# A change to a kernel

A Trainium2 kernel in Tile. Each change is traced through the code before it is run; then its result is given, and at the end why.

## The inputs

From the reference program:

~~~python
kernel_name = 'mk_prb_d1_jaxref_r8_73d949'
_drawn_inputs = setup_inputs
def setup_inputs(seed: int=0):
    np.random.seed(seed)
    _w = jnp.asarray
    def _L0_attn_setup():
        import jax, jax.numpy as jnp
        import numpy as np
        from math import sqrt
        ROPE_BASE = 6000.0
        def _rope_tables(seq_len, rope_dim, dtype):
            inv_freq = 1.0 / ROPE_BASE ** (jnp.arange(0, rope_dim, 2, dtype=jnp.float32) / rope_dim)
            t = jnp.arange(seq_len, dtype=jnp.float32)
            freqs = jnp.outer(t, inv_freq)
            emb = jnp.concatenate([freqs, freqs], axis=-1)
            return (jnp.cos(emb).astype(dtype), jnp.sin(emb).astype(dtype))
        def _rotate_half(x):
            x1, x2 = jnp.split(x, 2, axis=-1)
            return jnp.concatenate([-x2, x1], axis=-1)
        key = jax.random.key(seed)
        k1, k2, k3 = jax.random.split(key, 3)
        B, S, D = (2, 256, 128)
        H, DK = (16, 64)
        x = jax.random.normal(k1, (B, S, D), dtype=jnp.float32)
        W_qkv = jax.random.normal(k2, (3, H, DK, D), dtype=jnp.float32) * 0.02
        W_o = jax.random.normal(k3, (D, H * DK), dtype=jnp.float32) * 0.02
        return {'x': x, 'W_qkv': W_qkv, 'W_o': W_o}
    _L0_attn_in = _L0_attn_setup()
    def _L0_ffn_setup():
        import jax, jax.numpy as jnp
        import numpy as np
        TOP_K = 2
        key = jax.random.key(seed)
        ks = jax.random.split(key, 5)
        B, T, D, F, E = (2, 256, 128, 512, 8)
        x = jax.random.normal(ks[0], (B, T, D), dtype=jnp.float32)
        router_w = jax.random.normal(ks[1], (D, E + 1), dtype=jnp.float32) * 0.02
        router_b = jax.random.normal(ks[2], (E + 1,), dtype=jnp.float32) * 0.02
        w1 = jax.random.normal(ks[3], (E, D, F), dtype=jnp.float32) * 0.02
        w2 = jax.random.normal(ks[4], (E, F, D), dtype=jnp.float32) * 0.02
        return {'x': x, 'router_w': router_w, 'router_b': router_b, 'w1': w1, 'w2': w2}
    _L0_ffn_in = _L0_ffn_setup()
    _d = {'L0_attn_x': _L0_attn_in['x'], 'L0_attn_W_qkv': _L0_attn_in['W_qkv'], 'L0_attn_W_o': _L0_attn_in['W_o'], 'L0_ffn_router_w': _L0_ffn_in['router_w'], 'L0_ffn_router_b': _L0_ffn_in['router_b'], 'L0_ffn_w1': _L0_ffn_in['w1'], 'L0_ffn_w2': _L0_ffn_in['w2']}
    _x0 = _d['L0_attn_x']
    _d['L0_attn_x'] = jax.random.normal(jax.random.fold_in(jax.random.key(seed), 1), (32, 256, 128), dtype=_x0.dtype)
    del _x0
    return _d
def setup_inputs(seed=0):
    import zlib
    import numpy as np
    out = dict(_drawn_inputs(seed))
    spreads = {}
    factors = {'L0_ffn_router_b': 4.64,
     'L0_ffn_w1': 5.693,
     'L0_ffn_w2': 5.602,
     'L0_attn_W_qkv': 2.808,
     'L0_attn_W_o': 2.831}
    for name, (base, spread) in spreads.items():
        noise = np.random.default_rng([zlib.crc32(name.encode()), seed]).standard_normal(out[name].shape)
        drawn = base * np.exp(spread * noise) if base else spread * noise
        out[name] = jnp.asarray(drawn.astype(out[name].dtype))
    for name, factor in factors.items():
        out[name] = (out[name] * factor).astype(out[name].dtype)
    return out
~~~

## The kernel

This version passes the check below.

~~~python
import math
from contextlib import ExitStack
import numpy as np
import concourse.bass as bass
import concourse.tile as tile
from concourse import mybir
from concourse.masks import make_identity
from concourse._compat import with_exitstack
F32 = mybir.dt.float32
F32R = mybir.dt.float32r
BF16 = mybir.dt.bfloat16
I32 = mybir.dt.int32
U32 = mybir.dt.uint32
AF = mybir.ActivationFunctionType
ALU = mybir.AluOpType
AX = mybir.AxisListType
PSUM = bass.MemoryType.PSUM
DRAM = bass.MemoryType.DRAM
P = 128
SEQ = 256
D = 128
H = 16
DK = 64
FF = 512
E = 8
E1 = 9
GT = 512
BLK = 512
BIG = 1.0e30
ROPE_BASE = 6000.0
def n_blocks(ntok):
    return 2 * ntok // BLK + E
@with_exitstack
def tile_attention_moe(
    ctx: ExitStack,
    tc: tile.TileContext,
    x: bass.AP,
    wqk: bass.AP,
    wv: bass.AP,
    wo: bass.AP,
    rw: bass.AP,
    rb: bass.AP,
    w1: bass.AP,
    w2: bass.AP,
    rope: bass.AP,
    mask: bass.AP,
    tri: bass.AP,
    iota: bass.AP,
    out: bass.AP,
):
    nc = tc.nc
    NB_, S_, D_ = x.shape
    NTOK = NB_ * S_
    NT = NTOK // P
    NG = NTOK // GT
    NBLK = n_blocks(NTOK)
    NSLOT = NBLK * BLK
    NJ = NTOK // BLK
    xf = x.rearrange("b s d -> (b s) d")
    of = out.rearrange("b s d -> (b s) d")
    def grp(ap, g):
        return ap[g * GT : (g + 1) * GT, :].rearrange("(n p) d -> p n d", p=P)
    dram = ctx.enter_context(tc.tile_pool(name="dram", bufs=1, space=DRAM))
    dr3 = ctx.enter_context(tc.tile_pool(name="dr3", bufs=3, space=DRAM))
    cp = ctx.enter_context(tc.tile_pool(name="cp", bufs=1))
    p1 = ctx.enter_context(tc.tile_pool(name="p1", bufs=1))
    p2 = ctx.enter_context(tc.tile_pool(name="p2", bufs=2))
    p3 = ctx.enter_context(tc.tile_pool(name="p3", bufs=3))
    p4 = ctx.enter_context(tc.tile_pool(name="p4", bufs=4))
    p6 = ctx.enter_context(tc.tile_pool(name="p6", bufs=6))
    psA = ctx.enter_context(tc.tile_pool(name="psA", bufs=2, space=PSUM))
    psS = ctx.enter_context(tc.tile_pool(name="psS", bufs=2, space=PSUM))
    psT = ctx.enter_context(tc.tile_pool(name="psT", bufs=2, space=PSUM))
    psO = ctx.enter_context(tc.tile_pool(name="psO", bufs=1, space=PSUM))
    psY = ctx.enter_context(tc.tile_pool(name="psY", bufs=1, space=PSUM))
    xnd = dram.tile([NTOK, D], F32, name="xnd")
    xnt = dram.tile([NG, P, 2, GT], F32, name="xnt")
    accd = dram.tile([NTOK, D], F32, name="accd")
    xg = dram.tile([NSLOT + NTOK, D], F32, name="xg")
    wsc = dram.tile([E * P, 4 * FF], F32, name="wsc")
    eps = cp.tile([P, 1], F32, name="eps")
    nc.vector.memset(eps, 1e-5)
    warm = cp.tile([P, 1], F32, name="warm")
    nc.scalar.activation(warm, eps, AF.Sqrt)
    ident = cp.tile([P, P], F32, name="ident")
    make_identity(nc, ident)
    rope_sb = cp.tile([P, 2, SEQ], F32, name="rope_sb")
    mask_sb = cp.tile([P, 384], F32, name="mask_sb")
    cosb = rope_sb[:, 0:1, :].to_broadcast([P, 2, SEQ])
    sinb = rope_sb[:, 1:2, :].to_broadcast([P, 2, SEQ])
    def split(hi, lo, src):
        nc.scalar.copy(hi, src)
        nc.vector.tensor_tensor(out=lo, in0=src, in1=hi.bitcast(F32), op=ALU.subtract)
    def mm3(ps, ah, al, bh, bl, first=True, last=True):
        nc.tensor.matmul(ps, ah, bh, start=first, stop=False)
        nc.tensor.matmul(ps, ah, bl, start=False, stop=False)
        nc.tensor.matmul(ps, al, bh, start=False, stop=last)
    NQK = 2 * 2 * 4 * P
    wqk_h = cp.tile([P, NQK], F32R, name="wqk_h")
    wqk_l = cp.tile([P, NQK], F32R, name="wqk_l")
    wv_h = cp.tile([P, H * DK], F32R, name="wv_h")
    wv_l = cp.tile([P, H * DK], F32R, name="wv_l")
    wo_h = cp.tile([P, 8, P], F32R, name="wo_h")
    wo_l = cp.tile([P, 8, P], F32R, name="wo_l")
    rw_hl = cp.tile([P, 2, 16], F32R, name="rw_hl")
    def load_split(hi, lo, src):
        n = src.shape[1]
        t = p2.tile([P, 1024], F32, tag="wt", name="wtmp")
        nc.sync.dma_start(t[:, :n], src)
        for c in range(0, n, 512):
            d = slice(c, min(n, c + 512))
            split(hi[:, d], lo[:, d], t[:, d])
    def wqk_half(hq):
        c = slice(hq * 1024, (hq + 1) * 1024)
        load_split(wqk_h[:, c], wqk_l[:, c], wqk[:, c])
    rwt = cp.tile([P, 16], F32, name="rwt")
    rbb = cp.tile([P, E1], F32, name="rbb")
    def weights_rest():
        nc.vector.memset(rwt, 0.0)
        nc.sync.dma_start(rwt[:, :E1], rw)
        split(rw_hl[:, 0], rw_hl[:, 1], rwt)
        nc.sync.dma_start(rbb, rb.partition_broadcast(P))
        load_split(wo_h.rearrange("p a b -> p (a b)"), wo_l.rearrange("p a b -> p (a b)"), wo)
    tri_sb = cp.tile([P, P], BF16, name="tri_sb")
    ones_sb = cp.tile([P, P], BF16, name="ones_sb")
    NIO = iota.shape[1]
    iota_sb = cp.tile([P, NIO], F32, name="iota_sb")
    def route_constants():
        trit = p2.tile([P, P], F32, tag="trit", name="trit", bufs=1)
        nc.sync.dma_start(trit, tri)
        nc.vector.tensor_copy(tri_sb, trit)
        nc.vector.memset(ones_sb, 1.0)
        nc.sync.dma_start(iota_sb, iota)
    io_e = iota_sb[:, 0:E1]
    io_blk = iota_sb[:, 16 : 16 + NBLK]
    io_thr = iota_sb[:, 16 + NBLK : 16 + NBLK + NJ]
    io_p = iota_sb[:, NIO - 1 : NIO]
    io_tri = iota_sb[:, NIO - 65 : NIO - 1]
    rstd = cp.tile([P, NT], F32, name="rstd")
    mv = cp.tile([P, NT, 2], F32, name="mv")
    def load_x(g):
        xt = p3.tile([P, 4, D], F32, tag="xt", name="xt")
        nc.sync.dma_start(xt, grp(xf, g))
        return xt
    def moments(g, xt, i0, i1):
        bs = [p4.tile([P, 6], F32, tag="bs", name="bs") for _ in range(i0, i1)]
        for i in range(i0, i1):
            nc.vector.bn_stats(out=bs[i - i0], in_=xt[:, i, :])
        for i in range(i0, i1):
            nc.vector.bn_aggr(out=mv[:, g * 4 + i, :], in_=bs[i - i0])
    def spread(g0, g1):
        sl = slice(g0 * 4, g1 * 4)
        nc.scalar.activation(rstd[:, sl], mv[:, sl, 1], AF.Sqrt, bias=eps)
        nc.vector.reciprocal(rstd[:, sl], rstd[:, sl])
    lg = cp.tile([P, NT, E1], F32, name="lg")
    FIRST, MIDDLE, TURN, LAST = range(4)
    later = {}
    now = [0]
    def after(n, point, f):
        later.setdefault((now[0] + n, point), []).append(f)
    def run(point):
        q = later.pop((now[0], point), [])
        if point == TURN and len(q) > 1:
            later.setdefault((now[0] + 1, point), [])[:0] = q[1:]
            q = q[:1]
        for f in q:
            f()
    def norm(g, xt, xn, i0, i1):
        for i in range(i0, i1):
            t = g * 4 + i
            nc.vector.tensor_scalar(
                out=xn[:, i, :], in0=xt[:, i, :], scalar1=mv[:, t, 0:1], scalar2=rstd[:, t : t + 1],
                op0=ALU.subtract, op1=ALU.mult,
            )
        if i1 == 4:
            nc.sync.dma_start(grp(xnd, g), xn)
    def new_xn():
        return p2.tile([P, 4, D], F32, tag="xn", name="xn")
    def turn_x(xn):
        ps = psA.tile([P, GT], F32, tag="psA", name="ps_xt")
        for i in range(4):
            nc.tensor.transpose(ps[:, i * P : (i + 1) * P], xn[:, i, :], ident)
        return ps
    def keep_x(g, ps):
        hl = p2.tile([P, 2, GT], F32R, tag="xhl", name="xhl")
        split(hl[:, 0, :], hl[:, 1, :], ps)
        nc.sync.dma_start(xnt[g], hl.bitcast(F32))
        return hl
    def logits(hl):
        pl = psA.tile([P, 4, 128], F32, tag="psA", name="ps_lg")
        for i in range(4):
            t = slice(i * P, (i + 1) * P)
            nc.tensor.matmul(pl[:, i, 0:32], hl[:, 0, t], rw_hl.rearrange("p a b -> p (a b)"), start=True, stop=False)
            nc.tensor.matmul(pl[:, i, 0:16], hl[:, 1, t], rw_hl[:, 0], start=False, stop=True)
        return pl
    def keep_logits(g, pl):
        dst = lg[:, g * 4 : g * 4 + 4, :]
        nc.vector.tensor_tensor(out=dst, in0=pl[:, :, 0:E1], in1=rbb.unsqueeze(1).to_broadcast([P, 4, E1]), op=ALU.add)
        nc.vector.tensor_tensor(out=dst, in0=pl[:, :, 16 : 16 + E1], in1=dst, op=ALU.add)
    rope_engine = [nc.gpsimd]
    def proj_steps(g, hq, ready=None):
        st = {}
        def load():
            hl = ready
            if hl is None:
                hl = p2.tile([P, 2, GT], F32R, tag="xhl2", name="xhl2")
                nc.sync.dma_start(hl.bitcast(F32), xnt[g])
            st["hl"] = hl
            st["dq"] = dr3.tile([8, DK, 2, GT], F32, tag="dq", name="dq")
            st["r1"] = p2.tile([P, 2, GT], F32, tag="r1", name="r1")
            st["r2"] = p2.tile([P, 2, GT], F32, tag="r2", name="r2")
            st["n"] = p1.tile([P, 2, 2, GT], F32, tag="nn", name="nn")
            st["qk"] = []
            st["v"] = p2.tile([P, 4, 8 * DK], F32, tag="v", name="v")
        def wcols(q, k):
            c = ((hq * 2 + q) * 4 + k) * P
            return wqk_h[:, c : c + P], wqk_l[:, c : c + P]
        def rot(q, k):
            hl = st["hl"]
            wh, wl = wcols(q, k)
            ps = psA.tile([P, 2, SEQ], F32, tag="psA", name="ps_x")
            mm3(ps, wh, wl, hl[:, 0, :], hl[:, 1, :])
            a = p2.tile([P, 2, SEQ], F32, tag=f"ma{k}", name="ma", bufs=1)
            b = p2.tile([P, 2, SEQ], F32, tag=f"mb{k}", name="mb", bufs=1)
            nc.vector.tensor_tensor(out=a, in0=ps, in1=cosb, op=ALU.mult)
            nc.vector.tensor_tensor(out=b, in0=ps, in1=sinb, op=ALU.mult)
            st["x", k] = (a, b)
            if k == 0:
                return
            (x1c, x1s), (x2c, x2s) = st["x", 0], st["x", 1]
            v = lambda t: t[:, q, :].rearrange("p (a b) -> p a b", a=2)
            eng = rope_engine[0]
            eng.tensor_tensor(out=v(st["r1"]), in0=x1c, in1=x2s, op=ALU.subtract)
            eng.tensor_tensor(out=v(st["r2"]), in0=x2c, in1=x1s, op=ALU.add)
            if q == 1:
                dv = st["dq"].rearrange("h r a b -> h r (a b)")
                f = lambda t: t.rearrange("p a b -> p (a b)")
                nc.sync.dma_start(dv[:, 0:16, :], f(st["r1"]))
                nc.sync.dma_start(dv[:, 16:32, :], f(st["r2"]))
        def keep(k):
            hl = st["hl"]
            for q in range(2):
                wh, wl = wcols(q, 2 + k)
                ps = psA.tile([P, GT], F32, tag="psA", name="ps_n")
                mm3(ps, wh, wl, hl[:, 0, :], hl[:, 1, :])
                nc.scalar.copy(st["n"][:, k, q, :], ps)
            dv = st["dq"].rearrange("h r a b -> h r (a b)")
            nc.sync.dma_start(dv[4 * k : 4 * k + 4, 32:64, :], st["n"][:, k].rearrange("p a b -> p (a b)"))
            src = st["dq"].rearrange("(j w) r a b -> (w r) j a b", w=2)
            for j in (2 * k, 2 * k + 1):
                qk = p6.tile([P, 2, GT], F32, tag="qk", name="qk")
                nc.sync.dma_start(qk, src[:, j])
                st["qk"].append(qk)
        def val(i):
            hl = st["hl"]
            ps = psA.tile([P, 8 * DK], F32, tag="psA", name="ps_v")
            c = slice(hq * 8 * DK, (hq + 1) * 8 * DK)
            t = slice(i * P, (i + 1) * P)
            mm3(ps, hl[:, 0, t], hl[:, 1, t], wv_h[:, c], wv_l[:, c])
            nc.scalar.copy(st["v"][:, i, :], ps)
        steps = [
            lambda: (load(), rot(0, 0)), lambda: rot(0, 1), lambda: (rot(1, 0), val(0)), lambda: (rot(1, 1), val(1)),
            lambda: keep(0), lambda: keep(1), lambda: val(2), lambda: val(3),
        ]
        st["parts"] = load, rot, keep, val
        return st, steps
    G_MIX = 11 * NG // 16
    mixed = {}
    ysum = {}
    class Step:
        pass
    def scores(p):
        qk, t0 = p.st["qk"][p.j], p.b * SEQ
        s = [psS.tile([P, 384], F32, tag="psS", name="ps_s") for _ in range(2)]
        for c in range(2):
            for w in range(2):
                r = slice(w * DK, (w + 1) * DK)
                o = s[w][:, 0:P] if c == 0 else s[w][:, P:384]
                nc.tensor.matmul(
                    o, qk[r, 0, t0 + c * P : t0 + (c + 1) * P], qk[r, 1, t0 : t0 + (c + 1) * P],
                    start=True, stop=True,
                )
        p.s = s
        p.nm = p4.tile([P, 4], F32, tag="nm", name="nm")
        p.sm = p4.tile([P, 4], F32, tag="sm", name="sm")
        p.pr = [p6.tile([P, 384], F32, tag="pr", name="pr") for _ in range(2)]
    COLS = (slice(0, P), slice(P, 384))
    def exps(p, c):
        q = COLS[c]
        for w in range(2):
            k = slice(2 * w + c, 2 * w + c + 1)
            s = p.s[w][:, q]
            nc.vector.tensor_tensor_reduce(
                out=s, in0=s, in1=mask_sb[:, q], scale=-0.125, scalar=3.0e38,
                op0=ALU.add, op1=ALU.min, accum_out=p.nm[:, k],
            )
            nc.scalar.activation(p.pr[w][:, q], s, AF.Exp, bias=p.nm[:, k], scale=-1.0, accum_out=p.sm[:, k])
    def normalise(p, w):
        if w == 0:
            p.rs = p4.tile([P, 4], F32, tag="rs", name="rs")
            nc.vector.reciprocal(p.rs, p.sm)
        for c in range(2):
            e = p.pr[w][:, COLS[c]]
            k = slice(2 * w + c, 2 * w + c + 1)
            nc.vector.tensor_scalar(out=e, in0=e, scalar1=p.rs[:, k], scalar2=None, op0=ALU.mult)
    def flip(p):
        p.pt = []
        for w in range(2):
            pt = psT.tile([P, 384], F32, tag="psT", name="ps_t")
            for c in range(3):
                nc.tensor.transpose(pt[:, c * P : (c + 1) * P], p.pr[w][:, c * P : (c + 1) * P], ident)
            p.pt.append(pt)
    def keep_flip(p):
        p.et = []
        for w in range(2):
            et = p4.tile([P, 384], F32, tag="et", name="et")
            nc.scalar.copy(et, p.pt[w])
            p.et.append(et)
    def mix_in(p):
        st, j, b, t0 = p.st, p.j, p.b, p.b * SEQ
        if b == 0:
            st["o"] = psO.tile([P, GT], F32, tag="psO", name="ps_o")
        p.po = po = st["o"]
        v = st["v"]
        for c in range(2):
            for w in range(2):
                et = p.et[w]
                oo = po[w * DK : (w + 1) * DK, t0 : t0 + SEQ]
                hc = (2 * j + w) * DK
                if c == 0:
                    nc.tensor.matmul(oo, v[:, 2 * b, hc : hc + DK], et[:, 0:SEQ], start=True, stop=False)
                else:
                    nc.tensor.matmul(oo[:, P:], v[:, 2 * b + 1, hc : hc + DK], et[:, SEQ:], start=False, stop=True)
    def keep_high(p):
        p.oh = p2.tile([P, GT], F32R, tag="oh", name="oh")
        nc.scalar.copy(p.oh, p.po)
    def keep_low(p):
        p.ol = p2.tile([P, GT], F32R, tag="ol", name="ol")
        nc.vector.tensor_tensor(out=p.ol, in0=p.po, in1=p.oh.bitcast(F32), op=ALU.subtract)
        after(1, MIDDLE, lambda: project(p.g, p.hq * 4 + p.j, p.oh, p.ol))
    def project(g, c, oh, ol):
        if c == 0:
            ysum[g] = psY.tile([P, GT], F32, tag="psY", name="ps_y")
        mm3(ysum[g], wo_h[:, c, :], wo_l[:, c, :], oh, ol, first=c == 0, last=c == 7)
        if c == 7:
            after(1, FIRST, lambda: keep_y(g))
    def keep_y(g):
        ys = p2.tile([P, GT], F32, tag="ys", name="ys")
        nc.scalar.copy(ys, ysum.pop(g))
        xt = mixed.pop(g) if g >= G_MIX else load_x(g)
        after(1, TURN, lambda: finish(g, ys, xt))
    def finish(g, ys, xt):
        ps = psA.tile([P, 4, P], F32, tag="psA", name="ps_at")
        for i in range(4):
            nc.tensor.transpose(ps[:, i, :], ys[:, i * P : (i + 1) * P], ident)
        def done():
            nc.vector.tensor_tensor(out=xt, in0=xt, in1=ps, op=ALU.add)
            nc.sync.dma_start(grp(of if g >= G_MIX else accd, g), xt)
        after(1, FIRST, done)
    gate = cp.tile([P, NT, 2], F32, name="gate")
    slot = cp.tile([P, 2, NT], I32, name="slot")
    bidx = cp.tile([P, NBLK], I32, name="bidx")
    zero = cp.tile([P, D], F32, name="zero")
    def zero_step(i):
        def f():
            if i == 0:
                nc.vector.memset(zero, 0.0)
            ins = nc.sync.dma_start(
                xg[i * 8 * P : (i + 1) * 8 * P, :].rearrange("(n p) d -> p n d", p=P),
                zero.unsqueeze(1).to_broadcast([P, 8, D]),
            )
            tc.keep_in_program_order(ins)
        return f
    def expert_steps(e):
        st = {}
        def load():
            st["t"] = p2.tile([P, 2, FF], F32, tag="wt", name="ewt")
            nc.sync.dma_start(st["t"][:, 0, :], w1[e])
            nc.sync.dma_start(st["t"][:, 1, :], w2[e])
            st["hl"] = p2.tile([P, 2, 2, FF], F32R, tag="wt", name="ehl")
            after(2, LAST, lambda: half(0))
            after(3, LAST, lambda: half(1))
        def half(i):
            hl = st["hl"]
            nc.scalar.copy(hl[:, 0, i], st["t"][:, i])
            nc.gpsimd.tensor_tensor(
                out=hl[:, 1, i], in0=st["t"][:, i], in1=hl[:, 0, i].bitcast(F32), op=ALU.subtract
            )
            if i == 1:
                nc.sync.dma_start(wsc[e * P : (e + 1) * P, :], hl.bitcast(F32).rearrange("p a b c -> p (a b c)"))
        return [load, None, None]
    rt = {}
    def route_softmax(g0, g1):
        n = (g1 - g0) * 4
        sl = slice(g0 * 4, g1 * 4)
        B3 = [P, n, E1]
        lv = lg[:, sl, :]
        r = p2.tile([P, NT], F32, tag="r_a", name="r_a")
        nc.vector.tensor_reduce(out=r[:, :n], in_=lv, axis=AX.X, op=ALU.max)
        nc.vector.tensor_tensor(out=lv, in0=lv, in1=r[:, :n].unsqueeze(2).to_broadcast(B3), op=ALU.subtract)
        nc.scalar.activation(lv, lv, AF.Exp)
        def second():
            q = p2.tile([P, NT], F32, tag="r_a", name="r_b")
            nc.vector.tensor_reduce(out=q[:, :n], in_=lv, axis=AX.X, op=ALU.add)
            nc.vector.reciprocal(q[:, :n], q[:, :n])
            nc.vector.tensor_tensor(out=lv, in0=lv, in1=q[:, :n].unsqueeze(2).to_broadcast(B3), op=ALU.mult)
        after(1, LAST, second)
    tix = cp.tile([P, 2, NT], F32, name="tix")
    def route_top(g):
        tv = p2.tile([P, 4, 8], F32, tag="r_tv", name="r_tv")
        ti = p2.tile([P, 4, 8], U32, tag="r_ti", name="r_ti")
        for i in range(4):
            pv = lg[:, g * 4 + i, :]
            nc.vector.max(out=tv[:, i, :], in_=pv)
            nc.vector.max_index(out=ti[:, i, :], in_max=tv[:, i, :], in_values=pv)
        sl = slice(g * 4, g * 4 + 4)
        nc.vector.tensor_copy(gate[:, sl, :], tv[:, :, 0:2])
        nc.vector.tensor_copy(tix[:, :, sl], ti[:, :, 0:2].rearrange("p a b -> p b a"))
    def route_steps():
        B3 = [P, NT, E1]
        n3 = NT * E1
        ns = {}
        def view(k, i):
            return ns["big"][k][:, i * n3 : (i + 1) * n3].rearrange("p (a b) -> p a b", b=E1)
        def s0():
            ns["big"] = [p2.tile([P, 4 * FF], F32, tag="wt", name="r_big") for _ in range(2)]
            ns["oh"] = oh = [view(0, 1), view(0, 2)]
            for c in range(2):
                nc.vector.tensor_tensor(
                    out=oh[c], in0=tix[:, c, :].unsqueeze(2).to_broadcast(B3),
                    in1=io_e.unsqueeze(1).to_broadcast(B3), op=ALU.is_equal,
                )
        def s1():
            oh = ns["oh"]
            ns["m"] = p1.tile(B3, BF16, tag="r_m", name="r_m")
            nc.vector.tensor_tensor(out=ns["m"], in0=oh[0], in1=oh[1], op=ALU.add)
        HT = min(32, NT)
        def count(dst, lhs):
            def f():
                for a in range(0, NT, HT):
                    ps = psA.tile([P, HT, E1], F32, tag="psA", name="ps_r")
                    nc.tensor.matmul(ps, lhs, ns["m"][:, a : a + HT, :], start=True, stop=True)
                    nc.vector.tensor_copy(view(*dst)[:, a : a + HT, :], ps)
            return f
        def scan(k, i):
            def f():
                cur = ns.get("cur", view(0, 0))
                nxt = view(1, 1 + i)
                nc.vector.tensor_copy(nxt[:, 0:k, :], cur[:, 0:k, :])
                nc.vector.tensor_tensor(out=nxt[:, k:, :], in0=cur[:, k:, :], in1=cur[:, : NT - k, :], op=ALU.add)
                ns["cur"] = nxt
            return f
        def s2():
            pre, cur, tot = view(1, 0), ns["cur"], view(0, 0)
            nc.vector.tensor_tensor(out=pre, in0=pre, in1=cur, op=ALU.add)
            nc.vector.tensor_tensor(out=pre, in0=pre, in1=tot, op=ALU.subtract)
        def s3():
            cnt = ns["cur"][:, NT - 1, 0:E]
            cmp_ = p1.tile([P, E, NJ], F32, tag="r_cmp", name="r_cmp")
            nc.vector.tensor_tensor(
                out=cmp_, in0=cnt.unsqueeze(2).to_broadcast([P, E, NJ]),
                in1=io_thr.unsqueeze(1).to_broadcast([P, E, NJ]), op=ALU.is_gt,
            )
            nb = p1.tile([P, E], F32, tag="r_nb", name="r_nb")
            nc.vector.tensor_reduce(out=nb, in_=cmp_, axis=AX.X, op=ALU.add)
            c2 = p1.tile([P, E, E], F32, tag="r_c2", name="r_c2")
            nc.vector.tensor_tensor(
                out=c2, in0=nb.unsqueeze(1).to_broadcast([P, E, E]),
                in1=io_tri.rearrange("p (a b) -> p a b", a=E), op=ALU.mult,
            )
            beg = p1.tile([P, E], F32, tag="r_beg", name="r_beg")
            end = p1.tile([P, E], F32, tag="r_end", name="r_end")
            nc.vector.tensor_reduce(out=beg, in_=c2, axis=AX.X, op=ALU.add)
            nc.vector.tensor_tensor(out=end, in0=beg, in1=nb, op=ALU.add)
            base = p1.tile([P, E1], F32, tag="r_base", name="r_base")
            nc.vector.memset(base, float(NSLOT))
            nc.vector.tensor_scalar(out=base[:, 0:E], in0=beg, scalar1=float(BLK), scalar2=None, op0=ALU.mult)
            ns["base"], ns["end"] = base, end
        def s4():
            pre = view(1, 0)
            nc.vector.tensor_tensor(out=pre, in0=pre, in1=ns["base"].unsqueeze(1).to_broadcast(B3), op=ALU.add)
        def s5(c):
            def f():
                oh = ns["oh"][c]
                t0 = p2.tile([P, NT], F32, tag="r_a", name="r_t0")
                nc.vector.tensor_tensor(out=oh, in0=oh, in1=view(1, 0), op=ALU.mult)
                nc.vector.tensor_reduce(out=t0, in_=oh, axis=AX.X, op=ALU.add)
                nc.vector.tensor_copy(slot[:, c, :], t0)
            return f
        def s6():
            be = ns["big"][0][:, 3 * n3 : 3 * n3 + NBLK * E].rearrange("p (a b) -> p a b", b=E)
            nc.vector.tensor_tensor(
                out=be, in0=io_blk.unsqueeze(2).to_broadcast([P, NBLK, E]),
                in1=ns["end"].unsqueeze(1).to_broadcast([P, NBLK, E]), op=ALU.is_ge,
            )
            ej = p1.tile([P, NBLK], F32, tag="r_ej", name="r_ej")
            nc.vector.tensor_reduce(out=ej, in_=be, axis=AX.X, op=ALU.add)
            nc.vector.tensor_scalar(out=ej, in0=ej, scalar1=float(E - 1), scalar2=float(P), op0=ALU.min, op1=ALU.mult)
            nc.vector.tensor_scalar(out=ej, in0=ej, scalar1=io_p, scalar2=None, op0=ALU.add)
            nc.vector.tensor_copy(bidx, ej)
        out_ = [s0, s1, count((1, 0), tri_sb), count((0, 0), ones_sb)]
        k, i = 1, 0
        while k < NT:
            out_.append(scan(k, i))
            k, i = 2 * k, 1 - i
        return out_ + [s2, s3, s4, s5(0), s5(1), s6]
    scattered = []
    row_dep = mybir.DependencyInfo(mybir.DependencyClass.Sync, mybir.DependencyReason.DATA)
    def scatter_steps(g):
        box = {}
        def load():
            box["xn"] = p2.tile([P, 4, D], F32, tag=("xb", "hg")[g % 2], name="xn_g")
            tc.keep_in_program_order(nc.gpsimd.dma_start(box["xn"], grp(xnd, g)))
        def one(i):
            t = g * 4 + i
            for c in range(2):
                ins = nc.gpsimd.indirect_dma_start(
                    out=xg[:, :], out_offset=bass.IndirectOffsetOnAxis(ap=slot[:, c, t : t + 1], axis=0),
                    in_=box["xn"][:, i, :], in_offset=None,
                )
                tc.declare_no_dep(ins.ins, group="scatter", reason="every row of xg is written once")
                tc.add_to_no_dep_group("scatter", ins.ins)
                scattered.append(ins.ins.name)
                tc.keep_in_program_order(ins)
        return load, [lambda i=i: one(i) for i in range(4)]
    def moe():
        wts, xbs, hls, hhs, pys = {}, {}, {}, {}, {}
        def fetch(j):
            wt = p2.tile([P, 2, 2, FF], F32R, tag=("wt", "wt", "v")[j % 3], name="wt")
            wts[j] = wt
            nc.gpsimd.indirect_dma_start(
                out=wt.bitcast(F32).rearrange("p a b c -> p (a b c)"), out_offset=None, in_=wsc[:, :],
                in_offset=bass.IndirectOffsetOnAxis(ap=bidx[:, j : j + 1], axis=0),
            )
        def fetch_x(j):
            xb = p2.tile([P, 4, D], F32, tag="xb", name="xb")
            eng = nc.gpsimd if j < 2 else nc.sync
            ins = eng.dma_start(xb, xg[j * BLK : (j + 1) * BLK, :].rearrange("(n p) d -> p n d", p=P))
            if j < 2:
                tc.keep_in_program_order(ins)
            xbs[j] = xb
            for name in scattered:
                tc.add_manual_dep(ins.ins, name, row_dep, reason="rows of every scatter")
        def turn(j):
            xb = xbs.pop(j)
            ps = psT.tile([P, BLK], F32, tag="psT", name="ps_xb")
            for i in range(4):
                nc.tensor.transpose(ps[:, i * P : (i + 1) * P], xb[:, i, :], ident)
            hl = p2.tile([P, 2, BLK], F32R, tag="xhl", name="xbl")
            split(hl[:, 0], hl[:, 1], ps)
            hls[j] = hl
        def front(j, f):
            wt, hl = wts[j], hls[j]
            fc = slice(f * P, (f + 1) * P)
            pool, tag = ((psA, "psA"), (psS, "psS"))[f % 2]
            ph = pool.tile([P, BLK], F32, tag=tag, name="ps_h")
            mm3(ph, wt[:, 0, 0, fc], wt[:, 1, 0, fc], hl[:, 0, :], hl[:, 1, :])
            hg = p2.tile([P, BLK], F32, tag="hg", name="hg")
            nc.scalar.activation(hg, ph, AF.Gelu)
            hh = p6.tile([P, 2, BLK], F32R, tag="qk", name="hh")
            nc.vector.tensor_copy(hh[:, 0], hg)
            nc.vector.tensor_tensor(out=hh[:, 1], in0=hg, in1=hh[:, 0].bitcast(F32), op=ALU.subtract)
            hhs[j, f] = hh
        def back(j, f):
            wt, hh = wts[j], hhs.pop((j, f))
            fc = slice(f * P, (f + 1) * P)
            if f == 0:
                pool, tag = ((psO, "psO"), (psY, "psY"))[j % 2]
                pys[j] = pool.tile([P, BLK], F32, tag=tag, name="ps_my")
            mm3(pys[j], wt[:, 0, 1, fc], wt[:, 1, 1, fc], hh[:, 0], hh[:, 1], first=f == 0, last=f == 3)
            if f == 3:
                ys = p2.tile([P, BLK], F32, tag="ys", name="mys")
                nc.scalar.copy(ys, pys.pop(j))
                pys[j] = ys
        def store(j):
            ys = pys.pop(j)
            pt = psT.tile([P, 4, P], F32, tag="psT", name="ps_yt")
            for i in range(4):
                nc.tensor.transpose(pt[:, i, :], ys[:, i * P : (i + 1) * P], ident)
            yt = p2.tile([P, 4, D], F32, tag="oh", name="yt")
            nc.scalar.copy(yt, pt)
            nc.sync.dma_start(xg[j * BLK : (j + 1) * BLK, :].rearrange("(n p) d -> p n d", p=P), yt)
        LAG = 3
        last = 4 * NBLK + LAG + 3
        def start():
            fetch(0)
            fetch(1)
            fetch_x(0)
            fetch_x(1)
        def step(i):
            if i == 0:
                turn(0)
            if i == 1:
                fetch(2)
            j, f = divmod(i, 4)
            if j < NBLK:
                if f == 1 and j + 2 < NBLK:
                    fetch_x(j + 2)
                if f == 1 and j + 1 < NBLK:
                    turn(j + 1)
                front(j, f)
            k = i - LAG
            if 0 <= k < 4 * NBLK:
                back(*divmod(k, 4))
                if k % 4 == 3 and k // 4 + 3 < NBLK:
                    fetch(k // 4 + 3)
            k -= 2
            if k >= 0 and k % 4 == 3:
                store(k // 4)
        return start, [lambda i=i: step(i) for i in range(last)]
    def combine_steps(g):
        box = {}
        def one(i):
            if i == 0:
                box["ac"] = p3.tile([P, 4, D], F32, tag="xt", name="xt")
                nc.sync.dma_start(box["ac"], grp(xf if g >= G_MIX else accd, g))
            if i % 2 == 0:
                box[i // 2] = p2.tile([P, 2, 2, D], F32, tag=("xb", "hg")[i // 2], name="yy")
            t = g * 4 + i
            for c in range(2):
                ins = nc.gpsimd.indirect_dma_start(
                    out=box[i // 2][:, i % 2, c, :], out_offset=None, in_=xg[:, :],
                    in_offset=bass.IndirectOffsetOnAxis(ap=slot[:, c, t : t + 1], axis=0),
                )
        def add(i):
            ac, yy = box["ac"], box[i // 2]
            t = g * 4 + i
            for c in range(2):
                ins = nc.vector.scalar_tensor_tensor(
                    out=ac[:, i, :], in0=yy[:, i % 2, c, :], scalar=gate[:, t, c : c + 1], in1=ac[:, i, :],
                    op0=ALU.mult, op1=ALU.add,
                )
                tc.keep_in_program_order(ins)
            if i == 3 and g >= G_MIX:
                mixed[g] = ac
            elif i == 3:
                nc.sync.dma_start(grp(of, g), ac)
        return [lambda i=i: one(i) for i in range(4)], [lambda i=i: add(i) for i in range(4)]
    AHEAD = 3
    LATEK = 1
    PLACE = 1
    units = [(g, hq) for g in range(NG) for hq in range(2)]
    sts, todo = {}, []
    with tc.manual_schedule(engines={mybir.EngineType.PE}):
        x0 = load_x(0)
        moments(0, x0, 0, 4)
        spread(0, 1)
        wqk_half(0)
        nc.sync.dma_start(rope_sb, rope)
        xn0 = new_xn()
        norm(0, x0, xn0, 0, 4)
        hl0 = keep_x(0, turn_x(xn0))
        sts[0], steps = proj_steps(*units[0], ready=hl0)
        load, rot, keep, val = sts[0]["parts"]
        load()
        rot(0, 0)
        rot(0, 1)
        load_split(wv_h, wv_l, wv)
        rot(1, 0)
        rot(1, 1)
        keep(0)
        keep(1)
        wqk_half(1)
        val(0)
        val(1)
        val(2)
        val(3)
        nc.sync.dma_start(mask_sb, mask)
        sts[1], todo = proj_steps(*units[1], ready=hl0)
        weights_rest()
        keep_logits(0, logits(hl0))
        for f in todo[:AHEAD]:
            f()
        todo = todo[AHEAD:]
        for g in (1, 2):
            moments(g, load_x(g), 0, 4)
        spread(1, 3)
    ctx.enter_context(
        tc.manual_schedule(engines={mybir.EngineType.PE, mybir.EngineType.Activation})
    )
    flow = []
    for u, (g, hq) in enumerate(units):
        for j in range(4):
            for b in range(2):
                p = Step()
                p.u, p.g, p.hq, p.j, p.b = u, g, hq, j, b
                flow.append(p)
    NF = len(flow)
    MID = G_MIX * 16
    flow[MID:MID] = [None] * 3
    def moments_flow(g):
        xt = load_x(g)
        after(2, LAST, lambda: moments(g, xt, 0, 2))
        after(3, LAST, lambda: moments(g, xt, 2, 4))
    def norm_flow(g):
        xt, xn = load_x(g), new_xn()
        def turn():
            ps = turn_x(xn)
            after(1, FIRST, lambda: keep(ps))
        def keep(ps):
            hl = keep_x(g, ps)
            after(1, TURN, lambda: route(hl))
        def route(hl):
            pl = logits(hl)
            after(1, FIRST, lambda: keep_logits(g, pl))
        after(2, LAST, lambda: norm(g, xt, xn, 0, 2))
        after(3, LAST, lambda: norm(g, xt, xn, 2, 4))
        after(4, TURN, turn)
    def at(i):
        return flow[i] if 0 <= i < len(flow) else None
    def tick(i):
        p0, p1_, p2_, p3_ = at(i), at(i - 1), at(i - 2), at(i - 3)
        pair = p3_ is not None and p3_.b == 1
        run(FIRST)
        if pair:
            keep_high(p3_)
        if p2_:
            keep_flip(p2_)
        if p1_:
            normalise(p1_, 0)
        if p0:
            p0.st = sts[p0.u]
            scores(p0)
        if pair:
            keep_low(p3_)
        if p0:
            exps(p0, 0)
        if p1_:
            normalise(p1_, 1)
        if p0:
            exps(p0, 1)
        run(MIDDLE)
        if todo:
            todo.pop(0)()
        if p2_:
            mix_in(p2_)
        if p1_:
            flip(p1_)
        run(TURN)
        run(LAST)
    early = []
    bounds = [1, 3, 6, 10, NG]
    for a, b in zip(bounds, bounds[1:]):
        if a > 1:
            for g in range(a, b):
                early += [lambda g=g: moments_flow(g), None]
            early += [None, None, None]
            early.append(lambda a=a, b=b: spread(a, b))
        for g in range(a, b):
            early += [lambda g=g: norm_flow(g), None]
    early += [None] * 6 + [lambda: route_softmax(0, NG // 2), None, lambda: route_softmax(NG // 2, NG), None, None]
    tops = [lambda g=g: route_top(g) for g in range(NG)]
    early += tops + route_steps()
    rows, loads = [], []
    for g in range(NG):
        load, ones = scatter_steps(g)
        loads.append(load)
        rows += ones
    nrow = 0
    side = sum([expert_steps(e) for e in range(E)], []) + [route_constants] + [zero_step(i) for i in range((NSLOT + NTOK) // P // 8)]
    late, addq = [], []
    order = list(range(G_MIX))
    for n, g in enumerate(range(G_MIX, NG)):
        order.insert(PLACE + 3 * n, g)
    for g in order:
        fetches, adds = combine_steps(g)
        late += fetches
        addq += adds
    nlate, nadd = 0, 0
    LAGC = 5
    RATE = 1
    ROPE = 8
    HEAD, TAIL = (0, 0, 2), 6
    SIDE0 = 20
    i = 0
    while i < len(flow) + 3 or later:
        now[0] = i
        if i == MID:
            while nrow < len(rows):
                if nrow % 4 == 3 and loads:
                    loads.pop(0)()
                rows[nrow]()
                nrow += 1
            start, steps = moe()
            start()
        if i == MID + 3:
            while later:
                for point in range(4):
                    run(point)
                steps.pop(0)()
                now[0] += 1
            now[0] = i
            while len(steps) > TAIL:
                steps.pop(0)()
        m = i if i < MID else max(MID, i - 3)
        u, k = divmod(m, 8)
        if i == MID + 3 + ROPE:
            rope_engine[0] = nc.gpsimd
        if k == 0 and 0 < u < len(units) - 1 and not MID <= i < MID + 3:
            sts[u + 1], todo = proj_steps(*units[u + 1])
        tick(i)
        if MID <= i < MID + 3:
            for _ in range(HEAD[i - MID]):
                steps.pop(0)()
        elif i >= MID + 3:
            while steps:
                steps.pop(0)()
        if i < MID and side and i >= SIDE0 and (i % 2 == 0 or i % 4 == 1):
            f = side.pop(0)
            if f:
                f()
        if i < MID:
            if early:
                f = early.pop(0)
                if f:
                    f()
                if not early:
                    rope_engine[0] = nc.vector
                    assert not side
                    for f in loads[:3]:
                        f()
                    loads = loads[3:]
            elif k >= 2:
                for _ in range(RATE):
                    if nrow < len(rows):
                        if nrow % 4 == 3 and loads:
                            loads.pop(0)()
                        rows[nrow]()
                        nrow += 1
        elif i >= MID + 3:
            if k >= LATEK and nlate < len(late):
                late[nlate]()
                nlate += 1
            if nadd < nlate and (nlate - nadd > LAGC or nlate == len(late)):
                addq[nadd]()
                nadd += 1
        i += 1
    while nadd < len(addq):
        if nlate < len(late):
            late[nlate]()
            nlate += 1
        addq[nadd]()
        nadd += 1
_INS = ["x", "wqk", "wv", "wo", "rw", "rb", "w1", "w2", "rope", "mask", "tri", "iota"]
def constants(ntok):
    inv = (1.0 / np.float32(ROPE_BASE) ** (np.arange(0, 32, 2, dtype=np.float32) / np.float32(32))).astype(np.float32)
    ang = np.outer(np.arange(SEQ, dtype=np.float32), inv).astype(np.float32)
    rope = np.stack([np.cos(ang), np.sin(ang)]).astype(np.float32)
    rope = np.ascontiguousarray(np.tile(rope.transpose(2, 0, 1), (8, 1, 1)))
    dm = np.triu(np.full((P, P), -BIG, np.float32), 1)
    mask = np.concatenate([dm, np.zeros((P, P), np.float32), dm], axis=1)
    tri = np.triu(np.ones((P, P), np.float32), 1)
    nblk, nj = n_blocks(ntok), ntok // BLK
    row = np.zeros(16 + nblk + nj + 65, np.float32)
    row[:E1] = np.arange(E1)
    row[16 : 16 + nblk] = np.arange(nblk)
    row[16 + nblk : 16 + nblk + nj] = np.arange(nj) * BLK
    row[16 + nblk + nj : -1] = np.tril(np.ones((E, E), np.float32), -1).ravel()
    iota = np.tile(row, (P, 1)).astype(np.float32)
    iota[:, -1] = np.arange(P)
    return {"rope": rope, "mask": mask, "tri": tri, "iota": iota}
def layout(L0_attn_x, L0_attn_W_qkv, L0_attn_W_o, L0_ffn_router_w, L0_ffn_router_b, L0_ffn_w1, L0_ffn_w2):
    w = np.asarray(L0_attn_W_qkv)
    qk = w[:2].reshape(2, 2, 8, DK, D)
    parts = [qk[:, :, :, 0:16], qk[:, :, :, 16:32], qk[:, :, 0:4, 32:64], qk[:, :, 4:8, 32:64]]
    qk = np.stack([p.reshape(2, 2, P, D) for p in parts], axis=2)
    wqk = qk.transpose(1, 0, 2, 3, 4).reshape(2 * 2 * 4 * P, D).T
    wv = w[2].reshape(H * DK, D).T
    wo = np.asarray(L0_attn_W_o).T.reshape(8, P, D).transpose(1, 0, 2).reshape(P, 8 * D)
    w2 = np.asarray(L0_ffn_w2).reshape(E, 4, P, D).transpose(0, 2, 1, 3).reshape(E, P, 4 * D)
    d = {
        "x": L0_attn_x, "wqk": wqk, "wv": wv, "wo": wo, "rw": L0_ffn_router_w, "rb": L0_ffn_router_b,
        "w1": L0_ffn_w1, "w2": w2,
    }
    d = {k: np.ascontiguousarray(v) for k, v in d.items()}
    d.update(constants(L0_attn_x.shape[0] * L0_attn_x.shape[1]))
    return d
def kernel(**inputs):
    import concourse.bacc as bacc
    from concourse.bass_utils import run_bass_kernel_spmd
    data = layout(**inputs)
    nc = bacc.Bacc("TRN2", target_bir_lowering=False, num_devices=1)
    arrays, args = {}, []
    for name in _INS:
        a = data[name]
        arrays[f"in_{name}"] = a
        args.append(nc.dram_tensor(f"in_{name}", a.shape, mybir.dt.from_np(a.dtype), kind="ExternalInput").ap())
    shape = data["x"].shape
    args.append(nc.dram_tensor("out_0", shape, F32, kind="ExternalOutput").ap())
    with tile.TileContext(nc) as tc:
        tile_attention_moe(tc, *args)
    r = run_bass_kernel_spmd(nc, [arrays], core_ids=[0])
    return r.results[0]["out_0"]
~~~

## The check

Each version is built for the chip and then run in the instruction-level simulator with its race detector on. The run must end, and the outputs must be finite and agree with the reference within bounds. A version can fail by a data race, a semaphore race, a deadlock, NaN or inf, wrong values, a read of memory that it has not written, or a refusal by the build. The simulator fills memory that was never written with NaN and refuses most reads of bytes that still belong to an earlier tile. Tile gives a tile its slot at its first write; tiles of one tag take their slots in the order in which the code first writes them, while other ready work may be reordered; a deadlock over slots is found when the kernel is built.

## Change 1, to the kernel above

~~~diff
--- before.py
+++ after.py
@@ -29,7 +29,7 @@
 BIG = 1.0e30
 ROPE_BASE = 6000.0
 def n_blocks(ntok):
-    return 2 * ntok // BLK + E
+    return 2 * ntok // BLK + E - 1
 @with_exitstack
 def tile_attention_moe(
     ctx: ExitStack,
@@ -55,6 +55,7 @@
     NG = NTOK // GT
     NBLK = n_blocks(NTOK)
     NSLOT = NBLK * BLK
+    NROW = NSLOT + NTOK
     NJ = NTOK // BLK
     xf = x.rearrange("b s d -> (b s) d")
     of = out.rearrange("b s d -> (b s) d")
@@ -76,7 +77,7 @@
     xnd = dram.tile([NTOK, D], F32, name="xnd")
     xnt = dram.tile([NG, P, 2, GT], F32, name="xnt")
     accd = dram.tile([NTOK, D], F32, name="accd")
-    xg = dram.tile([NSLOT + NTOK, D], F32, name="xg")
+    xg = dram.tile([NROW, D], F32, name="xg")
     wsc = dram.tile([E * P, 4 * FF], F32, name="wsc")
     eps = cp.tile([P, 1], F32, name="eps")
     nc.vector.memset(eps, 1e-5)
@@ -262,7 +263,6 @@
             lambda: (load(), rot(0, 0)), lambda: rot(0, 1), lambda: (rot(1, 0), val(0)), lambda: (rot(1, 1), val(1)),
             lambda: keep(0), lambda: keep(1), lambda: val(2), lambda: val(3),
         ]
-        st["parts"] = load, rot, keep, val
         return st, steps
     G_MIX = 11 * NG // 16
     mixed = {}
@@ -360,14 +360,16 @@
     gate = cp.tile([P, NT, 2], F32, name="gate")
     slot = cp.tile([P, 2, NT], I32, name="slot")
     bidx = cp.tile([P, NBLK], I32, name="bidx")
+    used = cp.tile([P, 1], I32, name="used")
     zero = cp.tile([P, D], F32, name="zero")
     def zero_step(i):
         def f():
             if i == 0:
                 nc.vector.memset(zero, 0.0)
+            n = min(8, NROW // P - i * 8)
             ins = nc.sync.dma_start(
-                xg[i * 8 * P : (i + 1) * 8 * P, :].rearrange("(n p) d -> p n d", p=P),
-                zero.unsqueeze(1).to_broadcast([P, 8, D]),
+                xg[i * 8 * P : (i * 8 + n) * P, :].rearrange("(n p) d -> p n d", p=P),
+                zero.unsqueeze(1).to_broadcast([P, n, D]),
             )
             tc.keep_in_program_order(ins)
         return f
@@ -498,6 +500,7 @@
             nc.vector.tensor_scalar(out=ej, in0=ej, scalar1=float(E - 1), scalar2=float(P), op0=ALU.min, op1=ALU.mult)
             nc.vector.tensor_scalar(out=ej, in0=ej, scalar1=io_p, scalar2=None, op0=ALU.add)
             nc.vector.tensor_copy(bidx, ej)
+            nc.vector.tensor_copy(used, ns["end"][:, E - 1 : E])
         out_ = [s0, s1, count((1, 0), tri_sb), count((0, 0), ones_sb)]
         k, i = 1, 0
         while k < NT:
@@ -523,10 +526,10 @@
                 scattered.append(ins.ins.name)
                 tc.keep_in_program_order(ins)
         return load, [lambda i=i: one(i) for i in range(4)]
-    def moe():
+    def moe(j0, j1, rare=False):
         wts, xbs, hls, hhs, pys = {}, {}, {}, {}, {}
         def fetch(j):
-            wt = p2.tile([P, 2, 2, FF], F32R, tag=("wt", "wt", "v")[j % 3], name="wt")
+            wt = p2.tile([P, 2, 2, FF], F32R, tag="wt" if rare else ("wt", "wt", "v")[j % 3], name="wt")
             wts[j] = wt
             nc.gpsimd.indirect_dma_start(
                 out=wt.bitcast(F32).rearrange("p a b c -> p (a b c)"), out_offset=None, in_=wsc[:, :],
@@ -534,9 +537,9 @@
             )
         def fetch_x(j):
             xb = p2.tile([P, 4, D], F32, tag="xb", name="xb")
-            eng = nc.gpsimd if j < 2 else nc.sync
+            eng = nc.gpsimd if j < 2 or rare else nc.sync
             ins = eng.dma_start(xb, xg[j * BLK : (j + 1) * BLK, :].rearrange("(n p) d -> p n d", p=P))
-            if j < 2:
+            if j < 2 or rare:
                 tc.keep_in_program_order(ins)
             xbs[j] = xb
             for name in scattered:
@@ -581,32 +584,44 @@
             nc.scalar.copy(yt, pt)
             nc.sync.dma_start(xg[j * BLK : (j + 1) * BLK, :].rearrange("(n p) d -> p n d", p=P), yt)
         LAG = 3
-        last = 4 * NBLK + LAG + 3
+        last = 4 * (j1 - j0) + LAG + 3
         def start():
-            fetch(0)
-            fetch(1)
-            fetch_x(0)
-            fetch_x(1)
+            fetch(j0)
+            fetch(j0 + 1)
+            fetch_x(j0)
+            fetch_x(j0 + 1)
         def step(i):
             if i == 0:
-                turn(0)
+                turn(j0)
             if i == 1:
-                fetch(2)
-            j, f = divmod(i, 4)
-            if j < NBLK:
-                if f == 1 and j + 2 < NBLK:
+                fetch(j0 + 2)
+            j, f = j0 + i // 4, i % 4
+            if j < j1:
+                if f == 1 and j + 2 < j1:
                     fetch_x(j + 2)
-                if f == 1 and j + 1 < NBLK:
+                if f == 1 and j + 1 < j1:
                     turn(j + 1)
                 front(j, f)
             k = i - LAG
-            if 0 <= k < 4 * NBLK:
-                back(*divmod(k, 4))
-                if k % 4 == 3 and k // 4 + 3 < NBLK:
-                    fetch(k // 4 + 3)
+            if 0 <= k < 4 * (j1 - j0):
+                back(j0 + k // 4, k % 4)
+                if k % 4 == 3 and j0 + k // 4 + 3 < j1:
+                    fetch(j0 + k // 4 + 3)
             k -= 2
             if k >= 0 and k % 4 == 3:
-                store(k // 4)
+                store(j0 + k // 4)
+        def alone(j):
+            fetch(j)
+            fetch_x(j)
+            turn(j)
+            for f in range(4):
+                front(j, f)
+                if f:
+                    back(j, f - 1)
+            back(j, 3)
+            store(j)
+        if rare:
+            return None, [lambda j=j: alone(j) for j in range(j0, j1)]
         return start, [lambda i=i: step(i) for i in range(last)]
     def combine_steps(g):
         box = {}
@@ -636,7 +651,7 @@
             elif i == 3:
                 nc.sync.dma_start(grp(of, g), ac)
         return [lambda i=i: one(i) for i in range(4)], [lambda i=i: add(i) for i in range(4)]
-    AHEAD = 3
+    AHEAD = 4
     LATEK = 1
     PLACE = 1
     units = [(g, hq) for g in range(NG) for hq in range(2)]
@@ -651,21 +666,14 @@
         norm(0, x0, xn0, 0, 4)
         hl0 = keep_x(0, turn_x(xn0))
         sts[0], steps = proj_steps(*units[0], ready=hl0)
-        load, rot, keep, val = sts[0]["parts"]
-        load()
-        rot(0, 0)
-        rot(0, 1)
+        steps[0]()
+        steps[1]()
         load_split(wv_h, wv_l, wv)
-        rot(1, 0)
-        rot(1, 1)
-        keep(0)
-        keep(1)
+        steps[2]()
+        nc.sync.dma_start(mask_sb, mask)
+        for f in steps[3:]:
+            f()
         wqk_half(1)
-        val(0)
-        val(1)
-        val(2)
-        val(3)
-        nc.sync.dma_start(mask_sb, mask)
         sts[1], todo = proj_steps(*units[1], ready=hl0)
         weights_rest()
         keep_logits(0, logits(hl0))
@@ -757,7 +765,7 @@
         loads.append(load)
         rows += ones
     nrow = 0
-    side = sum([expert_steps(e) for e in range(E)], []) + [route_constants] + [zero_step(i) for i in range((NSLOT + NTOK) // P // 8)]
+    side = sum([expert_steps(e) for e in range(E)], []) + [route_constants] + [zero_step(i) for i in range(-(-NROW // P // 8))]
     late, addq = [], []
     order = list(range(G_MIX))
     for n, g in enumerate(range(G_MIX, NG)):
@@ -769,8 +777,9 @@
     nlate, nadd = 0, 0
     LAGC = 5
     RATE = 1
+    NMAIN = NTOK * 2 // BLK + 2
     ROPE = 8
-    HEAD, TAIL = (0, 0, 2), 6
+    HEAD, TAIL = (0, 0, 2), 0
     SIDE0 = 20
     i = 0
     while i < len(flow) + 3 or later:
@@ -781,7 +790,7 @@
                     loads.pop(0)()
                 rows[nrow]()
                 nrow += 1
-            start, steps = moe()
+            start, steps = moe(0, NMAIN)
             start()
         if i == MID + 3:
             while later:
@@ -792,6 +801,11 @@
             now[0] = i
             while len(steps) > TAIL:
                 steps.pop(0)()
+            number = nc.values_load(used[0:1, 0:1], min_val=0, max_val=NBLK)
+            with tc.If(number > NMAIN):
+                _, body = moe(NMAIN, NBLK, rare=True)
+                for f in body:
+                    f()
         m = i if i < MID else max(MID, i - 3)
         u, k = divmod(m, 8)
         if i == MID + 3 + ROPE:
~~~

### Trace

1. The hunks, in order.
 - `n_blocks`: `+ E` becomes `+ E - 1`. This feeds NBLK, NSLOT, `bidx`, `io_blk`, `be`, `ej` and `constants`.
 - `NROW = NSLOT + NTOK` names the rows of `xg`.
 - `st["parts"]` is removed.
 - New tile `used`, `[P, 1]` I32 in `cp`. `zero_step` gets a partial last chunk `n`.
 - `s6` gains `tensor_copy(used, ns["end"][:, E - 1 : E])`.
 - `moe(j0, j1, rare=False)`: indices offset by j0. The rare form uses tag `wt` only, gpsimd for `fetch_x`, and `alone(j)`.
 - `AHEAD` goes from 3 to 4.
 - The prologue calls `steps[...]`; the mask DMA moves earlier and `wqk_half(1)` later.
 - `side` uses a ceiling for the count of zero steps.
 - `NMAIN = NTOK * 2 // BLK + 2`; `TAIL` goes from 6 to 0; `moe(0, NMAIN)`.
 - `values_load` of `used`, then `tc.If(number > NMAIN)` round `moe(NMAIN, NBLK, rare=True)`.

2. Sizes. x is (32, 256, 128), so NTOK = 8192, NT = 64, NG = 16, NJ = 16. NBLK falls from 40 to 39, NSLOT is 19968, NROW is 28160. Can 39 blocks be too few? Eight experts share at most 16384 picks, and each ceiling adds at most 511/512, so the sum is at most (16384 + 8·511)/512 = 39.98, which is 39 whole blocks. The null class (index 8) has base NSLOT and at most one row per token, ending at row 28159. That closes it.

3. Views that depend on NBLK. `be` starts at column 3·576 = 1728 and takes 39·8 = 312, ending at 2040 of 2048. `iota` has 16 + 39 + 16 + 65 = 136 columns. `io_thr` is 55:71, `io_tri` is 71:135, `io_p` is 135:136; `constants` builds the same offsets from the same `n_blocks`. Consistent.

4. Zero fill. `-(-NROW // P // 8)` is -(-220 // 8) = 28. Steps 0 to 26 take n = 8. Step 27 takes `min(8, 220 - 216)` = 4, rows 27648 to 28160, with a `[P, 4, D]` source. Every row is covered once. The count was 28 before (224/8), so `side` keeps its length and `assert not side` sees the same pops.

5. `used`. `end = beg + nb`, and `beg` is the strict lower-triangle sum, so `end[:, 7]` is the total number of blocks. `cnt` comes from the `ones_sb` matmul plus the scan, so all partitions hold it, partition 0 included. `r_end` has one tile and stays valid from s3 to s6. The value is an integer of at most 39, exact in fp32 and as I32, and inside `max_val=NBLK`. Space: one small tile is added, while `iota_sb` and `bidx` each lose a column; growth is negligible.

6. Prologue. Without `parts`, is every name still bound? `load` is rebound by `load, ones = scatter_steps(g)` before its next use, and `norm_flow` defines its own `keep`. `steps[0]` contains `load()`. `steps[2]` runs `rot(1, 0)` and `val(0)`, and `val` reads `wv_h`; `load_split(wv_h, wv_l, wv)` stands before it. Unit 0 reads columns 0 to 1023 of `wqk_h`, filled by `wqk_half(0)`; unit 1 reads the rest, filled by `wqk_half(1)` before its `proj_steps`. The mask load is still ahead of the first `exps`. Each psA tile is emptied by DVE or ACT without needing a later PE instruction, so PE's fixed order cannot close a cycle there.

7. AHEAD = 4. Unit 1 runs rot(0,0) to rot(1,1) with val(0), val(1) in the prologue. Ticks 0 to 3 then run keep(0), keep(1), val(2), val(3). Does `qk` (6 slots) lock up? Unit 0 holds four. keep(0) at tick 0 takes five and six. keep(1) at tick 1 needs the slot of j = 0, released by the scores of ticks 0 and 1, which PE issues before that keep; then the slot of j = 1, released by the scores of tick 3. That last write is a DMA, and no PE or ACT work of ticks 1 to 3 reads its tile. The first reader is scores(8+6) in unit 1, at tick 14. `nn` has one slot, freed by unit 0's DMA out. No cycle.

8. The main MoE, j0 = 0, j1 = 34. `last` = 4·34 + 6 = 142. Step 0: turn(0), front(0, 0). Step 3: front(0, 3), then back(0, 0). Step 71: front(17, 3); k = 68 gives back(17, 0); k - 2 = 66 stores nothing. Step 138: back(33, 3). Step 140: k - 2 = 135, store(33). Step 141 does nothing. `fetch(k//4 + 3)` stops at 33. Each `wts`, `xbs` and `hls` entry is written before its use.

9. TAIL = 0. Before, six steps ran after the tick at MID + 3; now `while len(steps) > TAIL` drains them all, so store(33) is issued ahead of the conditional. The later `while steps` finds nothing. HEAD and the `while later` loop pop only a few of 142 steps, so no pop from an empty list.

10. Blocks 34 to 38. If `used` is 34 or less, no slot row of a real expert lies at or beyond 34·512, so skipping them leaves nothing undone. If it is more, `alone(j)` handles all five. Both branches give right values, whatever the routing counts are.

11. `alone` under slots. Which tiles live across it? MID = 11·16 = 176 is a group boundary, the three `None` entries and the `later` loop empty the attention pipe, so psO and psY are free. Unit 22's four `qk` and its `v` stay live, leaving two `qk` slots. The order is front 0, front 1, back 0, front 2, back 1, front 3, back 2, back 3; two `hh` tiles are live at most. `hg`, `xhl`, `xb`, `wt`, `ys` have two slots each, and their earlier tiles had their last reader in steps already issued. The rare form avoids `v`, where unit 22's tile is held. PSUM use is psT, psA/psS in turn and psO or psY by `j % 2`, each emptied by ACT or DVE.

12. Ordering of DRAM. The rare `fetch_x` reads `xg` rows written by scatters that were taken out of one another's dependencies, and it repeats `add_manual_dep` for every name in `scattered`. All 128 scatters (16 groups × 4 × 2) were issued at MID. The combine gathers read `xg[:, :]` after the conditional and so follow its stores in the access history. A DMA is complete only at its full count, by the Trainium skill's DMA page; the waits for that are Tile's to emit.

13. The conditional itself. Its contents are a discrete unit, and the condition is a register compare, the form `tc.If` takes. It sits inside `manual_schedule` for PE and Activation, and the manual edges reach from inside it to instructions outside. How the builder joins these is not in the printed lines. Nothing printed contradicts it. Gelu inside and Exp after it need table loads; the skill's activation-table page has the back end place loads per block, so a skipped branch need not leave the wrong set.

14. Weighing. No index, count, slot or value fault was found. The riskiest new access is the rare `fetch_x` of scattered rows inside the branch, closed by `tc.add_manual_dep(ins.ins, name, row_dep, ...)`. The residual risk is the builder's treatment of the conditional under manual schedule, either a refusal or a slot deadlock. The forecast is a pass.

Verdict before the run: it passes the check (chance of passing: 77 in 100).

### Result

The version deadlocked.

~~~text
DeadlockException: Deadlock detected!
Tile xhl2_15555 (needed by I-15556, InstDMACopy from kernel.py::208) is waiting for a slot of tag 'xhl2' (without tag= or offset=, a tile's tag is its name) of pool 'p2' (bufs=2); all of that tag's slots are held by xhl2_14573, xhl2_15044.
Tile xt_15456 (needed by I-15457, InstDMACopy from kernel.py::631) is waiting for a slot of tag 'xt' (without tag= or offset=, a tile's tag is its name) of pool 'p3' (bufs=3); all of that tag's slots are held by xt_14630, xt_14888, xt_15191.
Tile hh_14210 (needed by I-14189, BassTileConditionalBlock from kernel.py::805) is waiting for a slot of tag 'qk' of pool 'p6' (bufs=6); only 4 of that tag's slots are held (by qk_11346, qk_11348, qk_11411, qk_11413), but this control-flow block can't start until as many are free as its body uses.
If the tiles on a line above must be live at the same time, raise bufs= for their tag or give some of them another tag.
  line 904, in kernel: with tile.TileContext(nc) as tc:
~~~

## Trying a fix

The last tile line names the fault: the conditional block waits for tag `qk` of `p6`, 4 of whose 6 slots are held, by tiles matching unit 22's four `qk` tiles in count. Their `scores` follow the block in PE's fixed order, so two slots stay free. `alone` calls `front`, which gives `hh` tag `qk`; the block demands its body's slots up front, evidently more than two. Step 11 counted two live tiles as enough. The `xhl2` and `xt` lines likely show later work queued behind the block. `moe(NMAIN, NBLK, rare=True)` inside `tc.If` set this off. The rare `hh` needs slots idle at entry. Tag `r1` of `p2` has two of the same size; unit 22 is finished with them, and unit 23 fills them from later PE work.

~~~diff
--- before.py
+++ after.py
@@ -561,5 +561,6 @@
             hg = p2.tile([P, BLK], F32, tag="hg", name="hg")
             nc.scalar.activation(hg, ph, AF.Gelu)
-            hh = p6.tile([P, 2, BLK], F32R, tag="qk", name="hh")
+            hpool, htag = (p2, "r1") if rare else (p6, "qk")
+            hh = hpool.tile([P, 2, BLK], F32R, tag=htag, name="hh")
             nc.vector.tensor_copy(hh[:, 0], hg)
             nc.vector.tensor_tensor(out=hh[:, 1], in0=hg, in1=hh[:, 0].bitcast(F32), op=ALU.subtract)
~~~

The block then takes nothing from `qk`, and both `r1` slots are free at its entry. Two are enough inside: `back(j, f - 1)` precedes `front(j, f + 1)` on PE. Each slot keeps its 4 KiB per partition, so SBUF does not grow. The other tags of the body have no tile that must live across it. What remains is a fault hidden by the build's stop, in the conditional's register load, its manual dependencies or the race check. Chance of passing: 77 in 100.

The patched version passed the check.

The run confirms that the build completes once the rare `hh` leaves tag `qk`, so the patch cures the fault for the check; the patched version was not run on a chip. All parts of the change stay. Given up are `hh`'s six-slot tag, for two slots, in the branch. The bare pass does not show whether the branch was taken, nor how many `qk` slots its body had demanded.

## Why change 1 failed

The deciding rule comes from the message: a control-flow block starts when as many slots of a tag are free as its body uses. The printed order adds that work placed after the block on PE cannot free them. Before the change, `front` stood outside any block: each `hh` waited for one slot by itself, and two could rotate while unit 22 kept four.

On a chip. The build stops while the instructions are being ordered, so no program exists and nothing reaches a chip.

The trace in hindsight. Step 11 went wrong, at the right place. It counted "leaving two `qk` slots" and "two `hh` tiles are live at most", and let the two numbers match. That is the lifetime count for loose instructions, where each `back` frees a slot for a later `front`. It was assumed, without a check, to hold inside `tc.If`.

Step 13 had noted that the contents are a discrete unit but did not carry that into the slot count. The printed code gave a reason to ask: 20 `hh` tiles of tag `qk` in the body, four `qk` tiles read only by the `scores` of later ticks, and PE in manual order. Step 14's "slot deadlock" stayed a residual risk with no tag named.

Step 12 says that all scatters "were issued at MID"; many can be issued earlier, and the loop at MID finishes whatever is left.

To carry over. When work moves into a Tile control-flow block, check for each tag that the slots for the tiles first written in its body can all be free before the block starts, without help from instructions ordered after it; a rotation that suffices for loose instructions may not suffice for the block.
